# A change to a kernel

A Trainium2 kernel in raw Bass. Each change is traced through the code before it is run; then its result is given, and at the end why.

## The inputs

The reference program's inputs, by name, type and shape:

~~~text
x: float32 [4, 1024, 256]
ctx_1024: float32 [4, 154, 256]
fside_BxSxS2_0: float32 [4, 1024, 154]
L0_attn_cons_vec: float32 [16]
L0_attn_Wq: float32 [256, 256]
L0_attn_bq: float32 [256]
L0_attn_Wk: float32 [256, 256]
L0_attn_bk: float32 [256]
L0_attn_Wv: float32 [256, 256]
L0_attn_bv: float32 [256]
L0_attn_cg_W: float32 [256, 16]
L0_attn_cg_b: float32 [16]
L0_attn_am_W: float32 [16, 16]
L0_attn_am_b: float32 [16]
L0_attn_ca_Win: float32 [256, 768]
L0_attn_ca_bin: float32 [768]
L0_attn_ca_Wout: float32 [256, 256]
L0_attn_ca_bout: float32 [256]
L0_attn_mc_Win: float32 [256, 768]
L0_attn_mc_bin: float32 [768]
L0_attn_mc_Wout: float32 [256, 256]
L0_attn_mc_bout: float32 [256]
L0_attn_Wo: float32 [256, 256]
L0_attn_bo: float32 [256]
L0_xattn_Wq: float32 [256, 256]
L0_xattn_bq: float32 [256]
L0_xattn_Wk: float32 [256, 256]
L0_xattn_bk: float32 [256]
L0_xattn_Wv: float32 [256, 256]
L0_xattn_bv: float32 [256]
L0_xattn_Wo: float32 [256, 256]
L0_xattn_bo: float32 [256]
L0_xattn_distance_scaling: float32 []
L0_ffn_gate_w: float32 [256, 8]
L0_ffn_w_gate: float32 [8, 256, 512]
L0_ffn_w_up: float32 [8, 256, 512]
L0_ffn_w_down: float32 [8, 512, 256]
L0_ffn_ws_gate: float32 [256, 512]
L0_ffn_ws_up: float32 [256, 512]
L0_ffn_ws_down: float32 [512, 256]
~~~

## The kernel

This version passes the check below. Parts that the changes do not touch are left out, as marked.

~~~python
from collections import namedtuple
from contextlib import ExitStack
import concourse.bass as bass
from concourse import mybir
F32 = mybir.dt.float32
FR = mybir.dt.float32r
U32 = mybir.dt.uint32
I32 = mybir.dt.int32
ALU = mybir.AluOpType
ACT = mybir.ActivationFunctionType
AX = mybir.AxisListType
P = 128
B = 4
S = 1024
H = 256
KH = H // P
TOK = B * S
CH = 512
NT = CH // P
CPB = S // CH
NCH = TOK // CH
NH = 16
HD = H // NH
# ... lines 24 to 74 left out
def input_projections(nc, A, scr, ident):
    with ExitStack() as stack:
        k = Kit(nc, stack, "in")
        Q0, K0, G0, CQ, CK, V0, CV = (n * H for n in range(7))
# ... lines 79 to 81 left out
        amr = k.sb("amr", [HD + 2, NH])
        am = k.sb("am", [HD + 2, H])
        cons = k.sb("cons", [HD + 2, 1])
# ... lines 85 to 106 left out
        wcol = [G0, Q0, G0 + P, Q0 + P, K0, K0 + P, CQ, CQ + P, CK, CK + P]
# ... lines 108 to 122 left out
        def _(sp):
            for src, col in ((A["L0_attn_Wq"], Q0), (A["L0_attn_Wk"], K0), (A["L0_attn_Wv"], V0)):
# ... lines 125 to 135 left out
            sp.dma_start(amr[0:HD, :], A["L0_attn_am_W"]).then_inc(am_in, 16)
            sp.dma_start(amr[HD:HD + 1, :], A["L0_attn_am_b"].rearrange("(o n) -> o n", o=1)).then_inc(am_in, 16)
            sp.dma_start(amr[HD + 1:HD + 2, :], A["L0_attn_cg_b"].rearrange("(o n) -> o n", o=1)).then_inc(am_in, 16)
            sp.wait_ge(cons_set, 1)
            sp.dma_start(cons[0:HD, :], A["L0_attn_cons_vec"].rearrange("(p o) -> p o", o=1), allow_slow_non_contiguous=True).then_inc(cons_in, 16)
# ... lines 141 to 159 left out
            for n in range(4):
                sp.wait_ge(part_out[n], 16 * (1 + NCH * NS // 4))
# ... lines 162 to 164 left out
        def _(pool):
# ... lines 166 to 168 left out
            pool.memset(v16[:, :, :, :, HD:HD + 1], 1.0).then_inc(v_set, 1)
# ... lines 170 to 177 left out
        def _(pe):
# ... lines 179 to 183 left out
            def turn(i):
# ... lines 185 to 190 left out
            def chunk(i, hf, more):
                pe.wait_ge(xb_done, i + 2)
                la, lb = halves(xa[:, hf]), halves(xb[:, hf])
                for n in range(NB):
                    if n == TURN and more:
                        turn(i + 1)
# ... lines 197 to 210 left out
            turn(0)
# ... lines 212 to 215 left out
            for hf in range(CPB):
                chunk(NCH - CPB + hf, hf, hf == 0)
        @block.scalar
        def _(act):
# ... lines 220 to 248 left out
            for hf in range(CPB):
                chunk(NCH - CPB + hf, hf, 1 - hf)
        @block.vector
        def _(dve):
# ... lines 253 to 255 left out
            for kh in range(KH):
                dve.tensor_copy(raw[:, kh, G0:G0 + H].rearrange("p (h d) -> p h d", h=NH),
                                cg[:, kh].unsqueeze(2).broadcast_to([P, NH, HD])).then_inc(cg_done, 1)
            dve.wait_ge(am_in, 48)
            dve.tensor_copy(am[:].rearrange("p (h d) -> p h d", h=NH),
                            amr[:].unsqueeze(2).broadcast_to([HD + 2, NH, HD])).then_inc(am_done, 1)
# ... lines 262 to 273 left out
            def chunk(b, hf, more):
                i = CPB * b + hf
                for n in range(NB):
# ... lines 277 to 280 left out
                    if kinds[n] == "q":
# ... lines 282 to 285 left out
                        dve.scalar_tensor_tensor(out=t[:, s % 4], in0=pso[:, n % 2], scalar=bias[:, 0, j:j + 1],
                                                 in1=mod[:, j], op0=ALU.add, op1=ALU.mult).then_inc(ev_dve, 1)
# ... lines 288 to 299 left out
                    dve.tensor_tensor(v16[:, hf, tt, :, 0:HD], pso[:, n % 2, 0:H].rearrange("p (h d) -> p h d", h=NH),
# ... lines 301 to 321 left out
def attend_narrow(nc, scr, A, side):
    with ExitStack() as stack:
        k = Kit(nc, stack, "an")
        ONE, LAST = 4 * HD, P
# ... lines 326 to 361 left out
        def _(sp):
            def load(G, slot):
                sp.wait_ge(pv_done, PV0 + NSTEP * (G - NG + 1))
                for r, (qp, kp) in enumerate(((0, 0), (0, 1), (1, 0), (1, 1))):
                    for dst, src, part in ((qs, scr["q"], qp), (ks, scr["k"], kp)):
                        sp.dma_start(dst[r * HD:(r + 1) * HD, slot].bitcast(F32),
                                     src[part, bass.ds(G * GH * HD, GH * HD)].rearrange("(j d) n -> d j n", j=GH))\
# ... lines 369 to 499 left out
        def _(act):
            def group(b, g):
                G = b * NG + g
                for s in range(NSTEP):
                    for j in range(GH):
# ... lines 505 to 507 left out
                        act.activation(probs[:, s % 2, j], pst[:, (GH * s + j) % RING], ACT.Exp, scale=HD ** -0.5).then_inc(exp_done, 1)
# ... lines 509 to 518 left out
        def _(dve):
# ... lines 520 to 525 left out
            def finish(G, hq, first):
                dve.wait_ge(mx_done, 2 + NM * G + (hq + 1) * NM // CPB)
                dve.tensor_scalar(mneg[:, 0:GH * NT], m1[:, hq], -1.0, None, ALU.mult).then_inc(m_chain, 1)
# ... lines 529 to 566 left out
def wide_attentions(nc, A, scr, ident):
    with ExitStack() as stack:
# ... lines 569 to 571 left out
        NKIND = B * NP
        NGR = 2 * NKIND
        SLOT = 3
        NSTEP = CPB * KC
        STEPS = NGR * NSTEP
# ... lines 577 to 579 left out
        BLOCKS = NGR * CPB
# ... lines 581 to 599 left out
        W0, Q0, K0, V0, Y0 = 0, H, 2 * H, 3 * H, 2 * H
# ... lines 601 to 618 left out
        names = ("filled_q", "filled_k", "mneg_set", "ones_set", "mx_ready", "mx_done", "m_chain", "m_ready", "row_moved",
                 "st_ready", "exp_done", "pv_done", "acc_out", "pg_ready", "pg_free",
                 "w_in", "w_hi", "w_lo", "w_scaled", "small_in", "bo_done", "sel_set", "sel_made", "sel_done", "rs_zero",
# ... lines 622 to 625 left out
        (filled_q, filled_k, mneg_set, ones_set, mx_ready, mx_done, m_chain, m_ready, row_moved,
         st_ready, exp_done, pv_done, acc_out, pg_ready, pg_free,
         w_in, w_hi, w_lo, w_scaled, small_in, bo_done, sel_set, sel_made, sel_done, rs_zero,
# ... lines 629 to 642 left out
        HALF = NM // CPB
        def units(G, s):
            if G == 0 and s < HALF // 2:
                return range(HALF + 2 * s, HALF + 2 * s + 2)
            if G == NGR - 1:
                return range(0)
            at = HALF // 2 if G == 0 else 0
            over = NSTEP - at
            done = [min(NM, -(-max(0, x - at) * NM // over)) for x in (s, s + 1)]
            return range(NM + done[0], NM + done[1])
        def begin(kind, c):
# ... lines 654 to 661 stand in the diff
                for what, steps in plan.items():
                    for n, s in enumerate(steps):
                        work.setdefault(begin(kind, c) + s, []).append((kind, what, c, n))
        for x in range(BLOCKS):
            work.setdefault(KC * (x + 1) + 1, []).insert(0, ("attend", "sums", x, 0))
        END = max(work) + 4
        nth = {unit: n for n, unit in enumerate(unit for x in sorted(work) for unit in work[x])}
        queries = {unit[0:1] + unit[2:]: n for n, unit in enumerate(u for u in nth if u[1] == "query")}
        prepared = {begin(kind, c) - 2: (kind, c) for kind in ("joint", "norm") for c in range(NCH)}
        def at(x):
            return work.get(x, [])
        def past(kind, what, c, n):
            return nth[kind, what, c, n] + 1
        def before(kind, c):
            return ("joint", c - 1) if kind == "joint" else ("norm", c - 1) if c else ("joint", NCH - 1)
# ... lines 677 to 680 left out
        def raw_weights(ncols):
            return raw[:, 0:KH * ncols].rearrange("p (k n) -> p k n", k=KH)
# ... lines 683 to 690 left out
        def buffers(kind, c):
            return final if (kind, c) == ("norm", NCH - 1) else usual
        def turned(c):
            return (za[:], zb[:]) if c < NCH - 2 else split(ks0[:, 1]) if c == NCH - 2 else split(qs0[:, 1])
        def number(kind, c):
            return c + (NCH if kind == "norm" else 0)
# ... lines 697 to 715 left out
        def loadv(eng, G):
            m, g = source(G)
            b, pair = divmod(g, NP)
            eng.dma_start(vs[:, G % SLOT], scr[m + "v"][b * S:(b + 1) * S, pair * P:(pair + 1) * P]
                          .rearrange("(c p) n -> p c n", p=P)).then_inc(loadedv[G % SLOT], 16)
        block = stack.enter_context(nc.Block())
        @block.sync
        def _(sp):
            def load_first(G):
                for n in range(4):
                    load0(sp, G, n)
            def load_second(G):
                for n in range(2):
                    load1(sp, G, n)
# ... lines 730 to 748 left out
            def prepare(kind, c):
                b, hf = divmod(c, CPB)
                tok = slice(hf * CH, (hf + 1) * CH)
                m = "c" if kind == "joint" else "m"
                last = NP * b + NP + (0 if kind == "joint" else NKIND)
                sp.wait_ge(ev_out[hf], 48 * last)
                u = buffers(kind, c)
                sp.dma_start(den[:], scr[m + "den"][b * BH:(b + 1) * BH, tok].rearrange("x (k n) -> x k n", n=ND)).then_inc(den_in, 16)
                if u is final:
                    sp.wait_ge(pv_done, STEPS)
                elif number(kind, c):
                    earlier = before(kind, c)
                    sp.wait_ge(pg_ready, past(earlier[0], "mix", earlier[1], KH - 1))
                    sp.wait_ge(zb_done, KH * number(kind, c))
                sp.dma_start(u.c64, scr[m + "out"][b * H:(b + 1) * H, tok].rearrange("(c p) n -> p c n", p=P))\
                    .then_inc(c_last if u is final else c_in, 16)
                if number(kind, c):
                    sp.wait_ge(comb_out, 16 * min(number(kind, c), NCH))
                else:
                    sp.wait_ge(self_out, 32)
                if kind == "joint":
                    craw_v = scr["craw"].rearrange("(x r) n -> x r n", r=AH)
                    for n in range(KH):
                        sp.dma_start(a[:, n], craw_v[b * NH + n * NH // KH:b * NH + (n + 1) * NH // KH, 0:HD, tok]).then_inc(a_in, 16)
                else:
                    sp.dma_start(u.a, scr["comb"][b * H:(b + 1) * H, tok].rearrange("(c p) n -> p c n", p=P))\
                        .then_inc(a_last if u is final else a_in, 16)
                sp.wait_ge(recip_lo, number(kind, c) + 1)
                for part in range(2):
                    sp.dma_start(scr["rwide"][part, b * BH:(b + 1) * BH, tok].rearrange("x (k n) -> x k n", n=ND), recip[:, part])\
                        .then_inc(recip_out, 16)
                sp.wait_ge(recip_out, 32 * number(kind, c) + 32)
                if kind == "joint":
                    sp.wait_ge(rs_zero, 1)
                if number(kind, c):
                    earlier = before(kind, c)
                    sp.wait_ge(pg_ready, past(earlier[0], "narrow" if earlier[0] == "joint" else "wide", earlier[1], KH - 1))
                for part in range(2):
                    if kind == "joint":
                        sp.dma_start(rs[32 * part:32 * part + NH].bitcast(F32), scr["rself"][part, b * NH:(b + 1) * NH, tok]).then_inc(rs_in, 16)
                    sp.dma_start(rs[32 * part + NH:32 * part + NH + BH].bitcast(F32), scr["rwide"][part, b * BH:(b + 1) * BH, tok])\
                        .then_inc(rs_in, 16)
            def load_residual(c):
                u = buffers("norm", c)
                if u is final:
                    sp.wait_ge(pv_done, STEPS)
                elif c:
                    sp.wait_ge(pg_free, past("norm", "out", c - 1, NT - 1))
                else:
                    sp.wait_ge(mv_out, 16 * NCH)
                sp.dma_start(u.v64, A["x"].rearrange("b s h -> (b s) h")[c * CH:(c + 1) * CH].rearrange("(t p) h -> p t h", p=P))\
                    .then_inc(x_last if u is final else x_in, 16)
            def store_query(kind, c, n):
                b, hf = divmod(c, CPB)
                q = queries[kind, c, n]
                name = ("mq", "mk")[n // KH] if kind == "joint" else "xq"
                sp.wait_ge(pg_free, past(kind, "query", c, n))
                sp.dma_start(scr[name][:, b * H + n % KH * P:b * H + (n % KH + 1) * P, hf * CH:(hf + 1) * CH].rearrange("a p n -> p a n"),
                             buffers(kind, c).ab[:, q % ABR]).then_inc(ab_out[q % ABR], 16)
            def store_joined(c):
                b, hf = divmod(c, CPB)
                sp.wait_ge(pg_free, past("joint", "mix", c, KH - 1))
                sp.dma_start(scr["comb"][b * H:(b + 1) * H, hf * CH:(hf + 1) * CH].rearrange("(c p) n -> p c n", p=P), a[:])\
                    .then_inc(comb_out, 16)
            def store_values(c):
                sp.wait_ge(pg_free, past("joint", "value", c, NT - 1))
                sp.dma_start(scr["mv"][c * CH:(c + 1) * CH].rearrange("(t p) c -> p t c", p=P), v64[:]).then_inc(mv_out, 16)
            def store_norm(c):
                sp.wait_ge(x1_done, NT * c + NT)
                sp.dma_start(scr["x1"][c * CH:(c + 1) * CH].rearrange("(t p) h -> p t h", p=P), buffers("norm", c).x1).then_inc(x1_out, 16)
            def joint_weights():
                sp.dma_start(raw_weights(4 * H)[:, :, W0:W0 + H], A["L0_attn_ca_Wout"].rearrange("(k p) n -> p k n", p=P)).then_inc(w_in, 16)
                sp.dma_start(raw_weights(4 * H)[:, :, Q0:Q0 + 3 * H], A["L0_attn_mc_Win"].rearrange("(k p) n -> p k n", p=P)).then_inc(w_in, 16)
# ... lines 822 to 829 left out
                sp.dma_start(x1[:].rearrange("p t h -> p (t h)")[:, 0:NSELF], craw_v[:, HD].rearrange("x (k n) -> x k n", n=NSELF)).then_inc(self_in, 16)
            def norm_weights():
                for r in range(ABR):
                    sp.wait_ge(ab_out[r], 16 * 4 * NCH // ABR)
                for first, name in ((W0, "L0_attn_mc_Wout"), (Q0, "L0_xattn_Wq"), (Y0, "L0_attn_Wo")):
                    sp.dma_start(raw_weights(3 * H)[:, :, first:first + H], A[name].rearrange("(k p) n -> p k n", p=P)).then_inc(w_in, 16)
            load_first(0)
            load_second(0)
            loadv(sp, 0)
# ... lines 839 to 848 stand in the diff
                    store(CPB * G - 1)
                    if G == NKIND + 2:
                        norm_weights()
                j, o = G - 2, G - 2 - NKIND
                if 1 <= j <= NCH:
                    store_values(j - 1)
                if o >= 0:
                    load_residual(o)
                if o >= 1:
                    for n in range(KH):
                        store_query("norm", o - 1, n)
                if 0 <= j < NCH:
                    store_joined(j)
                if G + 1 < NGR:
# ... lines 863 to 869 left out
                if 0 <= j < NCH:
                    for n in range(4):
                        store_query("joint", j, n)
                if 0 <= j + 1 < NCH:
                    prepare("joint", j + 1)
                elif 0 <= o + 1 < NCH:
                    prepare("norm", o + 1)
                if o >= 0:
                    store_norm(o)
                if G + 1 < NGR:
# ... lines 880 to 889 stand in the diff
                    store_query("norm", c, n)
                if c == NCH - 2:
                    store_norm(NCH - 1)
            for qh in range(CPB):
                sp.wait_ge(ev_out[qh], 48 * NGR)
            for r in range(ABR):
                sp.wait_ge(ab_out[r], 16 * (len(queries) // ABR))
            sp.wait_ge(comb_out, 16 * NCH)
            sp.wait_ge(mv_out, 16 * NCH)
            sp.wait_ge(x1_out, 16 * NCH)
# ... lines 900 to 916 left out
        def _(pool):
            def split_weights(done, src, first, kh):
                part = slice(first, first + H)
                pool.tensor_copy(w[:, 0, kh, part], src[:, kh, part]).then_inc(w_hi, 1)
                pool.wait_ge(w_hi, done + 1)
                pool.tensor_tensor(w[:, 1, kh, part], src[:, kh, part], w[:, 0, kh, part].bitcast(F32), ALU.subtract).then_inc(w_lo, 1)
            links = [0]
            def link(instruction):
                instruction.then_inc(chain, 1)
                links[0] += 1
                pool.wait_ge(chain, links[0])
            def slopes(c):
                pool.wait_ge(mv_done, NT * c + NT)
                if c:
# ... lines 931 to 937 stand in the diff
                    link(pool.tensor_tensor(rstd[:], rstd[:], half[:], ALU.mult))
                pool.sem_inc(rstd_done, 1)
            for slot in range(2):
                pool.memset(qs1[BHD:P, slot].bitcast(F32), 0.0).then_inc(filled_q, 1)
            pool.memset(self32[:], 1.0).then_inc(sel_made, 1)
            pool.wait_ge(sel_made, 1)
            selector_steps(pool, self32, ((0, HD, 0), (0, HD, P), (NH, BHD, 0), (NH, BHD, P)), sel_made)
            pool.wait_ge(filled_q, 2)
            for x in range(END):
                if x < STEPS:
                    add_up(pool, 1, x)
                if x == NSTEP // 2:
                    pool.wait_ge(small_in, 16 * 7)
                    pool.tensor_scalar(bo[:, 0], boraw[:, 0], CAUSAL_W, None, ALU.mult).then_inc(bo_done, 1)
                    pool.tensor_scalar(bo[:, 1], boraw[:, 1], META_W, None, ALU.mult).then_inc(bo_done, 1)
                    pool.tensor_scalar(bias[:, 2], bias[:, 2], HD ** -0.5, None, ALU.mult).then_inc(bo_done, 1)
                    pool.wait_ge(w_in, 32)
                if NSTEP // 2 < x <= NSTEP // 2 + 8:
                    n = x - NSTEP // 2 - 1
                    split_weights(n, raw_weights(4 * H), n // KH * H, n % KH)
                if x == begin("norm", 0) + 2:
# ... lines 959 to 977 stand in the diff
                    if kind == "norm" and what == "mix" and n == KH - 1:
                        pool.wait_ge(*((x_last, 16) if u is final else (x_in, 16 * c + 16)))
                        pool.tensor_tensor(u.v64[:], u.v64[:], obias[:].unsqueeze(1).broadcast_to([P, NT, H]), ALU.add).then_inc(xo_done, 1)
        @block.tensor
        def _(pe):
            def maxima(G, n):
# ... lines 984 to 1029 left out
            def glue(kind, what, c, n):
# ... lines 1031 to 1039 left out
                    for j in range(HP):
                        last = pe.matmul(dst[j * ONES:(j + 1) * ONES], ones[:], sums[:, c % CPB, j], start=True, stop=True)
                    last.then_inc(pg_ready, 1)
                elif what == "wide":
                    pe.wait_ge(sel_done, 2)
                    pe.wait_ge(rs_in, 64 * (c + 1) if kind == "joint" else 64 * NCH + 32 * (c + 1))
                    pe.matmul(dst, sel[:, KH + n], rs[:], start=True, stop=True).then_inc(pg_ready, 1)
# ... lines 1047 to 1053 stand in the diff
                elif what == "query":
# ... lines 1055 to 1067 stand in the diff
                    mm3(pe, dst[:, 0:H], [b.za[:, x, tok] for x in range(KH)], [b.zb[:, x, tok] for x in range(KH)],
                        [w[:, 0, x, first:first + H] for x in range(KH)], [w[:, 1, x, first:first + H] for x in range(KH)])\
                        .then_inc(pg_ready, 1)
                elif what == "turn":
                    pe.wait_ge(x1_done, NT * c + NT)
                    for tt in range(NT):
                        last = pe.transpose(dst[:, tt * P:(tt + 1) * P], b.x1[:, tt, n * P:(n + 1) * P], ident[:])
# ... lines 1075 to 1080 left out
            for x in range(END):
# ... lines 1082 to 1085 left out
                for kind, what, c, n in at(x):
                    glue(kind, what, c, n)
        @block.scalar
        def _(act):
# ... lines 1090 to 1094 left out
            def answer(kind, what, c, n):
                u = nth[kind, what, c, n]
                b = buffers(kind, c)
                if what == "query":
# ... lines 1099 to 1102 left out
                    if kind == "norm" and c == 0:
                        act.wait_ge(w_lo, 14)
                    elif kind == "joint" and c == 0:
                        act.wait_ge(w_lo, 8)
                    by = bias[:, n // KH, n % KH:n % KH + 1] if kind == "joint" else bias[:, 2, n:n + 1]
                    act.activation(b.ab[:, q % ABR, 0].bitcast(FR), pg[:, u % 2], ACT.Identity, bias=by).then_inc(hi_done, 1)
                elif what == "turn":
                    act.wait_ge(pg_ready, u + 1)
                    act.activation(turned(c)[0][:, n], pg[:, u % 2], ACT.Copy).then_inc(xa_done, 1)
            def follow(kind, what, c, n):
                i = number(kind, c)
                b = buffers(kind, c)
                if what == "wide":
                    act.wait_ge(pg_free, past(kind, what, c, n))
                    if i and b is usual:
                        earlier = before(kind, c)
                        act.wait_ge(pg_ready, past(earlier[0], "mix", earlier[1], KH - 1))
                    act.activation(b.cna[:, n], b.c64[:, n], ACT.Copy).then_inc(cna_done, 1)
                    if kind == "norm":
                        act.wait_ge(*((a_last, 16) if b is final else (a_in, 32 * NCH + 16 * c + 16)))
                        act.activation(b.a[:, n], b.a[:, n], ACT.Identity, bias=bo[:, 1, n:n + 1], scale=1.0 - META_W).then_inc(rb_done, 1)
                elif what == "narrow":
                    act.wait_ge(pg_free, past(kind, what, c, n))
                    act.activation(a[:, n], a[:, n], ACT.Identity, bias=bo[:, 0, n:n + 1]).then_inc(rb_done, 1)
                elif what == "mix":
                    act.wait_ge(pg_free, past(kind, what, c, n))
                    if i > NCH and b is usual:
                        act.wait_ge(pg_ready, past("norm", "query", c - 1, KH - 1))
                    elif i and b is usual:
                        act.wait_ge(pg_ready, past("joint", "value", i - 1, NT - 1))
                    act.activation(b.za[:, n], b.a[:, n], ACT.Copy).then_inc(za_done, 1)
            act.wait_ge(mneg_set, 1)
            for x in range(END):
                if x == NSTEP:
                    act.wait_ge(bo_done, 3)
                for kind, what, c, n in at(x - 1):
                    answer(kind, what, c, n)
                for kind, what, c, n in at(x - 2):
                    follow(kind, what, c, n)
                if x < STEPS:
# ... lines 1143 to 1145 left out
                            if j == 0:
                                act.wait_ge(pv_done, x - RING + 1)
                            act.wait_ge(sum_done[j], adds_of(x - RING))
                        act.activation(probs[:, x % RING, j], pst[:, j], ACT.Exp, scale=BHD ** -0.5).then_inc(exp_done, 1)
                    if x % KC == 1 and x > KC:
                        copy_out(x // KC - 1)
# ... lines 1152 to 1160 stand in the diff
                            load0(act, G + 2, s // 2 - 3)
                        if s == 14:
                            loadv(act, G + 2)
                elif x == STEPS:
                    copy_out(BLOCKS - 1)
        @block.vector
        def _(dve):
# ... lines 1168 to 1176 left out
            def finish(G, hq):
# ... lines 1178 to 1180 left out
                dve.tensor_scalar(mneg[:, 0:HP * NT], m1[:, hq, 0], -1.0, None, ALU.mult).then_inc(m_chain, 1)
# ... lines 1182 to 1187 left out
            def answer(kind, what, c, n):
# ... lines 1189 to 1197 left out
                elif what == "wide":
                    dve.wait_ge(*((c_last, 16) if b is final else (c_in, 16 * i + 16)))
                    dve.tensor_tensor(b.c64[:, n], b.c64[:, n], src, ALU.mult).then_inc(pg_free, 1)
                elif what == "narrow":
                    dve.wait_ge(a_in, 32 * c + 32)
                    dve.scalar_tensor_tensor(out=a[:, n], in0=a[:, n], scalar=1.0 - CAUSAL_W, in1=src, op0=ALU.mult, op1=ALU.mult)\
                        .then_inc(pg_free, 1)
                elif what == "mix":
                    dve.wait_ge(rb_done, KH * i + n + 1)
                    dve.scalar_tensor_tensor(out=b.a[:, n], in0=src, scalar=CAUSAL_W if kind == "joint" else META_W, in1=b.a[:, n],
                                             op0=ALU.mult, op1=ALU.add).then_inc(pg_free, 1)
                elif what == "query":
                    q = queries[kind, c, n]
                    by = bias[:, n // KH, n % KH:n % KH + 1] if kind == "joint" else bias[:, 2, n:n + 1]
# ... lines 1212 to 1214 left out
                elif what == "value":
# ... lines 1216 to 1220 left out
                elif what == "out":
                    if n == 0:
                        dve.wait_ge(xo_done, c + 1)
                        if c and b is usual:
                            dve.wait_ge(x1_out, 16 * c)
                            dve.wait_ge(pg_ready, past("norm", "turn", c - 1, KH - 1))
# ... lines 1227 to 1231 left out
                elif what == "turn":
# ... lines 1233 to 1241 left out
            def normalise(c):
                dve.wait_ge(rstd_done, c + 1)
                x1 = buffers("norm", c).x1
                for n in range(NT):
                    dve.tensor_scalar(x1[:, n], x1[:, n], mv[:, n, 0:1], rstd[:, n:n + 1], ALU.subtract, ALU.mult).then_inc(x1_done, 1)
# ... lines 1247 to 1266 left out
            for x in range(END):
                for kind, what, c, n in at(x - 1):
# ... lines 1269 to 1274 left out
                for kind, what, c, n in at(x - 1):
                    if what == "out" and n == NT - 1:
                        deviations(c)
                for kind, what, c, n in at(x - 2):
                    if what == "wide":
# ... lines 1280 to 1283 left out
                for kind, what, c, n in at(x - 3):
# ... lines 1285 to 1302 left out
def project_and_norm(nc, A, scr, ident, cross, keep=None):
    with ExitStack() as stack:
        k = Kit(nc, stack, "pc" if cross else "ps")
        NR, width = (NH, HD) if cross else (BH, BHD)
        NW = H if cross else 3 * H
        Y0, W0, Q0 = 0, H, 2 * H
# ... lines 1309 to 1351 left out
        def _(sp):
            if cross:
                craw_v = scr["craw"].rearrange("(x r) n -> x r n", r=AH)
                sp.dma_start(den[:], craw_v[:, HD].rearrange("x (k n) -> x k n", n=NDEN)).then_inc(den_in, 16)
            else:
                sp.dma_start(den[:], scr["cden"].rearrange("x (k n) -> (x k) n", n=NDEN)).then_inc(den_in, 16)
            sp.dma_start(raw[:, :, Y0:Y0 + H], A[wname].rearrange("(k p) n -> p k n", p=P)).then_inc(w_in, 16)
            sp.dma_start(obias[:], rows(A["L0_xattn_bo" if cross else "L0_attn_bo"])).then_inc(small_in, 16)
            if not cross:
                sp.dma_start(raw[:, :, W0:W0 + H], A["L0_attn_mc_Wout"].rearrange("(k p) n -> p k n", p=P)).then_inc(w_in, 16)
                sp.dma_start(raw[:, :, Q0:Q0 + H], A["L0_xattn_Wq"].rearrange("(k p) n -> p k n", p=P)).then_inc(w_in, 16)
# ... lines 1363 to 1369 left out
            def load(b, hf):
                sp.wait_ge(pb_done, 4 * b + 4)
                cols = slice(hf * CH, (hf + 1) * CH)
                if cross:
                    for c in range(KH):
                        sp.dma_start(c64[:, hf, c], craw_v[bass.ds(b * NH + c * NH // KH, NH // KH), 0:HD, cols])\
# ... lines 1376 to 1388 left out
            def load_residual(b, hf):
                sp.wait_ge(x1_done, NT * (2 * b + hf) + NT)
                sp.dma_start(xt[:, hf], residual[bass.ds(b * S + hf * CH, CH)].rearrange("(t p) h -> p t h", p=P))\
                    .then_inc(res_in[hf], 16)
            def batch(b, ahead):
                if cross and ahead >= 1:
                    for hf in range(CPB):
                        load_residual(b + 1, hf)
# ... lines 1397 to 1400 left out
                for hf in range(CPB):
                    if not cross:
# ... lines 1403 to 1405 left out
                        if ahead >= 1:
                            load_residual(b + 1, hf)
# ... lines 1408 to 1424 left out
            for hf in range(CPB):
                if not cross:
                    load_joined(0, hf)
                load_residual(0, hf)
# ... lines 1429 to 1443 left out
        def _(pool):
# ... lines 1445 to 1449 left out
            def mix(b, hf):
# ... lines 1451 to 1453 left out
            def batch(b, more):
# ... lines 1455 to 1460 left out
                if more:
                    for hf in range(CPB):
                        mix(b + 1, hf)
# ... lines 1464 to 1467 left out
            if not cross:
                for hf in range(CPB):
                    mix(0, hf)
# ... lines 1471 to 1474 left out
        def _(pe):
# ... lines 1476 to 1484 left out
            def mix(b, hf):
# ... lines 1486 to 1488 left out
                for c in range(KH):
                    w = slice(W0 + c * P, W0 + (c + 1) * P)
                    mm3(pe, pw[:, c], halves(wa, w), halves(wb, w), [cna[:, hf, x] for x in range(KH)],
                        [cnb[:, hf, x] for x in range(KH)]).then_inc(pw_ready, 1)
            def normalise(b, hf):
# ... lines 1494 to 1501 left out
                for tt in range(NT):
                    pe.wait_ge(y_done, NT * i + tt + 1)
                    tok = slice(tt * P, (tt + 1) * P)
                    mm3(pe, po[:, tt % 2, 0:H], [x[:, tok] for x in la], [x[:, tok] for x in lb],
                        halves(wa, slice(Y0, Y0 + H)), halves(wb, slice(Y0, Y0 + H))).then_inc(y_ready, 1)
            def turn(b, hf):
# ... lines 1508 to 1515 left out
            def queries(b, hf):
                i = 2 * b + hf
                pe.wait_ge(xb_done, i + 2)
                for n in range(KH):
                    pe.wait_ge(t_done, KH * i + n + 1)
                    w = slice(Q0 + n * P, Q0 + (n + 1) * P)
                    mm3(pe, po[:, n], halves(wa, w), halves(wb, w), halves(xa[:, hf]), halves(xb[:, hf])).then_inc(po_ready, 1)
            def batch(b, more):
# ... lines 1524 to 1529 left out
                for hf in range(CPB):
                    if more and not cross:
                        mix(b + 1, hf)
                    turn(b, hf)
# ... lines 1534 to 1537 left out
            if not cross:
                for hf in range(CPB):
                    mix(0, hf)
# ... lines 1541 to 1544 left out
        def _(act):
# ... lines 1546 to 1557 left out
            def mix(b, hf):
# ... lines 1559 to 1569 left out
            def turn(b, hf):
# ... lines 1571 to 1573 left out
            def queries(b, hf):
                i = 2 * b + hf
                for s in range(KH):
                    act.wait_ge(po_ready, KH * i + s + 1)
                    act.wait_ge(b_done, KH * i + s + 1)
                    act.activation(t[:, hf, s], po[:, s], ACT.Identity, bias=small[:, 1, s:s + 1], scale=HD ** -0.5)\
                        .then_inc(t_done, 1)
            def batch(b, more):
# ... lines 1582 to 1586 left out
                for hf in range(CPB):
                    if more and not cross:
                        mix(b + 1, hf)
                    turn(b, hf)
# ... lines 1591 to 1594 left out
            if not cross:
                for hf in range(CPB):
                    mix(0, hf)
# ... lines 1598 to 1601 left out
        def _(dve):
# ... lines 1603 to 1619 left out
            if not cross:
                dve.wait_ge(small_in, 48)
                dve.tensor_scalar(small[:, 0], small_raw[:, 0], META_W, None, ALU.mult).then_inc(small_done, 1)
                dve.tensor_scalar(small[:, 1], small_raw[:, 1], HD ** -0.5, None, ALU.mult).then_inc(small_done, 1)
# ... lines 1624 to 1628 left out
            def spread_sums(b):
                for hf in range(CPB):
                    dve.wait_ge(raw_in[hf], 16 * RAWS * (b + 1))
                for hf in range(CPB):
                    for n in range(KH):
                        dve.wait_ge(pb_ready, 2 * (2 * b + hf) + n + 1)
                        dve.tensor_tensor(cn[:, hf, n], c64[:, hf, n], pb[:, n], ALU.mult).then_inc(pb_done, 1)
# ... lines 1636 to 1639 left out
            def mix(b, hf):
                i = 2 * b + hf
                for c in range(KH):
                    dve.wait_ge(mixed, 4 + KH * i + c + 1)
                    dve.wait_ge(pw_ready, KH * i + c + 1)
                    dve.scalar_tensor_tensor(out=z[:, hf, c], in0=pw[:, c], scalar=META_W, in1=z[:, hf, c],
                                             op0=ALU.mult, op1=ALU.add).then_inc(z_done, 1)
            def normalise(b):
# ... lines 1648 to 1667 left out
                for n in range(NB):
                    dve.tensor_scalar(x1[:, n // NT, n % NT], res[:, n], mv[:, n, 0:1], rstd[:, n:n + 1], ALU.subtract, ALU.mult)\
                        .then_inc(x1_done, 1)
            def turn(b, hf):
# ... lines 1672 to 1686 left out
            def batch(b, more):
# ... lines 1688 to 1692 left out
                for hf in range(CPB):
                    if more and not cross:
                        mix(b + 1, hf)
                    turn(b, hf)
# ... lines 1697 to 1702 left out
            if not cross:
                for hf in range(CPB):
                    mix(0, hf)
# ... lines 1706 to 1708 left out
def context_projections(nc, A, scr, ident, dist, distF, distT):
    with ExitStack() as stack:
# ... lines 1711 to 1724 left out
        names = ("zeroed", "ones_set", "wa_done", "w_done", "s_chain", "ln_done", "scaled", "px_ready", "xa_done",
                 "xb_done", "k_ready", "t_done", "a_done", "b_done", "v_ready", "v_done", "pd_ready", "pd_act", "pd_dve",
                 "stored", "rounded")
        (zeroed, ones_set, wa_done, w_done, s_chain, ln_done, scaled, px_ready, xa_done, xb_done, k_ready, t_done, a_done,
# ... lines 1729 to 1756 left out
        def _(pool):
# ... lines 1758 to 1764 left out
            pool.memset(v16[0:E2, :, :, HD:HD + 1], 1.0).then_inc(ones_set, 1)
# ... lines 1766 to 1768 left out
            for b in range(B):
                pool.wait_ge(scaled, b + 1)
# ... lines 1771 to 1773 left out
        def _(pe):
# ... lines 1775 to 1796 left out
            for n, (b, e, hq) in enumerate(d_units):
                pe.wait_ge(scaled, b + 1)
# ... lines 1799 to 1824 left out
        def _(dve):
# ... lines 1826 to 1836 left out
            dve.tensor_scalar(negated[:], scaling[:], -1.0, None, ALU.mult).then_inc(s_chain, 1)
# ... lines 1838 to 1840 left out
            for b in range(B):
                dve.wait_ge(ln_done, b + 1)
                dve.tensor_scalar(dist[:, b], dist[:, b], nabs[:, 0:1], None, ALU.mult).then_inc(scaled, 1)
# ... lines 1844 to 1848 left out
            for n in range(NE_):
                dve.wait_ge(v_ready, n + 1)
                dve.tensor_tensor(v16[0:E2, n, :, 0:HD], po[0:E2, n % 2, 0:H].rearrange("p (h d) -> p h d", h=NH),
# ... lines 1852 to 1857 left out
def attend_cross(nc, scr, ident, distF, distT):
    with ExitStack() as stack:
        k = Kit(nc, stack, "ac")
        HP = 2
        ONE, MROW = 4 * HD, P - 1
# ... lines 1863 to 1892 left out
        def _(sp):
            def load(G):
# ... lines 1895 to 1897 left out
                rows_ = slice(G * GH * HD, (G + 1) * GH * HD)
                for r, (qp, kp) in enumerate(((0, 0), (0, 1), (1, 0), (1, 1))):
                    at = slice(r * HD, (r + 1) * HD)
                    sp.dma_start(qs[at, slot].bitcast(F32), scr["xq"][qp, rows_].rearrange("(j d) n -> d j n", j=GH))\
                        .then_inc(loaded[slot], 16)
                    sp.dma_start(ks[at, slot].rearrange("p j e n -> p j (e n)").bitcast(F32),
# ... lines 1904 to 2079 left out
NX = 10
def route(nc, A, scr, ident, xa, xb, acc, other, slot, which, until, w):
    with ExitStack() as stack:
# ... lines 2083 to 2098 left out
        after = k.sb("after", [P, NTILE, NE])
# ... lines 2100 to 2139 left out
        def _(pe):
            def turn(c):
# ... lines 2142 to 2148 left out
            for c in range(NCH):
# ... lines 2150 to 2153 left out
                if c >= 1:
                    turn(c - 1)
            turn(NCH - 1)
# ... lines 2157 to 2161 left out
        def _(act):
            for c in range(NCH):
# ... lines 2164 to 2170 left out
        def _(dve):
# ... lines 2172 to 2178 left out
            def pick_first(src, high, onehot):
                link(dve.tensor_reduce(high[:], src[:], AX.X, ALU.max))
                link(dve.tensor_tensor(equal[:], src[:], over(high), ALU.is_equal))
                link(dve.tensor_tensor(ranked[:], equal[:], rank[:].unsqueeze(1).broadcast_to(grid), ALU.mult))
# ... lines 2183 to 2193 left out
            for c in range(NCH):
                dve.wait_ge(t_ready, c + 1)
                dve.tensor_copy(logits[:, c * NT:(c + 1) * NT], pt[:, c % 2, 0:NT]).then_inc(t_done, 1)
            dve.wait_ge(t_done, NCH)
# ... lines 2198 to 2202 left out
            link(dve.tensor_tensor(prob[:], prob[:], over(total), ALU.mult))
            dve.wait_ge(rank_set, NE)
            pick_first(prob, high1, first)
            link(dve.scalar_tensor_tensor(out=masked[:], in0=first[:], scalar=-2.0, in1=prob[:], op0=ALU.mult, op1=ALU.add))
# ... lines 2207 to 2211 left out
            link(dve.tensor_tensor(acc[:, :, H + 1], high1[:], total[:], ALU.mult))
            link(dve.tensor_tensor(other[:, :, 1], high2[:], total[:], ALU.mult))
            dve.wait_ge(c_ready, 1)
            link(dve.tensor_copy(within[:], counted[:, 1]))
            link(dve.tensor_tensor_scan(running[:].rearrange("p e t -> p (e t)"), restart[:].rearrange("p e t -> p (e t)"),
                                        within[:].rearrange("p e t -> p (e t)"), 0.0, ALU.mult, ALU.add))
# ... lines 2218 to 2221 left out
            link(dve.tensor_tensor_scan(end[:], plain[:], blocks[:], 0.0, ALU.mult, ALU.add))
# ... lines 2223 to 2236 left out
def run_experts(nc, scr, ident, xa, xb, acc, other, slot, which, until, w, moved, out):
    with ExitStack() as stack:
# ... lines 2239 to 2247 left out
        ROUNDS = (NTILE - 1) // NX - 1
# ... lines 2249 to 2259 left out
        py = k.ps("py", [P, BT, CH])
# ... lines 2261 to 2347 left out
        def _(pe):
# ... lines 2349 to 2379 left out
            def turn(i, buf, uses):
# ... lines 2381 to 2420 left out
            at = offset(e)
# ... lines 2422 to 2441 left out
            at = tiles(NX * ROUNDS, ROUNDS, NX)
# ... lines 2443 to 2511 left out
        def _(dve):
            def product(u, buf):
                dve.wait_ge(gated_done, u + 3)
                dve.wait_ge(u_ready, u + 1)
                dve.tensor_tensor(hid[:, buf], gated[:, buf], pu[:, buf], ALU.mult).then_inc(hid_done, 1)
# ... lines 2517 to 2547 left out
            def slopes(q):
                dve.wait_ge(std_done, q + 1)
                dve.reciprocal(rstd[:, q % 2], std[:, q % 2]).then_inc(rstd_done, 1)
                dve.wait_ge(rstd_done, q + 1)
                for n in range(BT):
                    dve.scalar_tensor_tensor(out=lean[:, q % 2, n:n + 1], in0=mv[:, q % 2, n, 0:1], scalar=-1.0,
                                             in1=rstd[:, q % 2, n:n + 1], op0=ALU.mult, op1=ALU.mult).then_inc(lean_done, 1)
# ... lines 2555 to 2656 left out
~~~

## The check

Each version is built for the chip and then run in the instruction-level simulator with its race detector on. The run must end, and the outputs must be finite and agree with the reference within bounds. A version can fail by a data race, a semaphore race, a deadlock, NaN or inf, wrong values, a read of memory that it has not written, or a refusal by the build. The simulator fills memory that was never written with NaN and refuses most reads of bytes that still belong to an earlier tile.

## Change 1, to the kernel above

~~~diff
--- before.py
+++ after.py
@@ -654,8 +654,8 @@
             if kind == "joint":
                 return NSTEP * (c + 2)
             return NSTEP * (c + 2 + NKIND) if c < NCH - 1 else NSTEP * (NCH + NKIND) + LAG
-        JOINT = dict(wide=(2, 2), narrow=(3, 3), mix=(5, 6), query=(9, 10, 11, 12), value=(13, 14, 15, 16))
-        NORM = dict(wide=(2, 2), mix=(5, 6), out=(9, 10, 11, 12), turn=(16, 17), query=(19, 20))
+        JOINT = dict(wide=(2, 2), narrow=(3, 3), mix=(6, 7), query=(10, 11, 12, 13), value=(14, 14, 15, 15))
+        NORM = dict(wide=(3, 3), mix=(6, 7), out=(10, 10, 11, 11), turn=(16, 17), query=(20, 21))
         work = {}
         for c in range(NCH):
             for kind, plan in (("joint", JOINT), ("norm", NORM)):
@@ -839,10 +839,6 @@
             max_row(0, 0)
             load_first(1)
             max_row(0, 1)
-            load_second(1)
-            loadv(sp, 1)
-            load_first(2)
-            loadv(sp, 2)
             joint_weights()
             for G in range(NGR):
                 if G:
@@ -880,10 +876,10 @@
                     max_row(G + 1, 1)
             store(BLOCKS - 1)
             load_residual(NCH - 2)
+            prepare("norm", NCH - 1)
+            load_residual(NCH - 1)
             for n in range(KH):
                 store_query("norm", NCH - 3, n)
-            prepare("norm", NCH - 1)
-            load_residual(NCH - 1)
             store_norm(NCH - 2)
             for c in (NCH - 2, NCH - 1):
                 for n in range(KH):
@@ -931,7 +927,7 @@
                     pool.wait_ge(x1_done, NT * c)
                 link(pool.tensor_scalar(ve[:], mv[:, :, 1], EPS, None, ALU.add))
                 link(pool.tensor_scalar(rstd[:].bitcast(I32), ve[:].bitcast(I32), -0.5, float(0x5f3759df), ALU.mult, ALU.add))
-                for _ in range(4):
+                for _ in range(3):
                     link(pool.tensor_tensor(half[:], rstd[:], rstd[:], ALU.mult))
                     link(pool.tensor_tensor(half[:], half[:], ve[:], ALU.mult))
                     link(pool.tensor_scalar(half[:], half[:], -0.5, 1.5, ALU.mult, ALU.add))
@@ -959,19 +955,19 @@
                     pool.wait_ge(w_in, 32 + 48)
                     pool.wait_ge(pg_ready, past("joint", "value", NCH - 1, NT - 1))
                     for n in range(2 * KH):
-                        if n >= KH:
-                            scaled = raw_weights(3 * H)[:, n % KH, Q0:Q0 + H]
-                            pool.tensor_scalar(scaled, scaled, HD ** -0.5, None, ALU.mult).then_inc(w_scaled, 1)
-                            pool.wait_ge(w_scaled, n % KH + 1)
-                        split_weights(8 + n, raw_weights(3 * H), (W0, Q0)[n // KH], n % KH)
+                        split_weights(8 + n, raw_weights(3 * H), (W0, Y0)[n // KH], n % KH)
                 if x == begin("norm", 0) + 4:
                     for n in range(KH):
-                        split_weights(12 + n, raw_weights(3 * H), Y0, n)
+                        scaled = raw_weights(3 * H)[:, n, Q0:Q0 + H]
+                        pool.tensor_scalar(scaled, scaled, HD ** -0.5, None, ALU.mult).then_inc(w_scaled, 1)
+                        pool.wait_ge(w_scaled, n + 1)
+                        split_weights(12 + n, raw_weights(3 * H), Q0, n)
+                for kind, what, c, n in at(x - 1):
+                    if what == "out" and n == NT - 1:
+                        slopes(c)
                 for kind, what, c, n in at(x - 2):
                     i = number(kind, c)
                     u = buffers(kind, c)
-                    if what == "out" and n == NT - 1:
-                        slopes(c)
                     if what == "mix":
                         pool.wait_ge(za_done, KH * i + n + 1)
                         pool.tensor_tensor(u.zb[:, n], u.a[:, n], u.za[:, n].bitcast(F32), ALU.subtract).then_inc(zb_done, 1)
@@ -1047,7 +1043,7 @@
                 elif what == "narrow":
                     pe.matmul(dst, sel[:, n], rs[:], start=True, stop=True).then_inc(pg_ready, 1)
                 elif what == "mix":
-                    pe.wait_ge(w_lo, 8 if kind == "joint" else 12)
+                    pe.wait_ge(w_lo, 8 if kind == "joint" else 10)
                     pe.wait_ge(cnb_done, KH * i + KH)
                     mm3(pe, dst, [cols(0, x, W0 + n * P) for x in range(KH)], [cols(1, x, W0 + n * P) for x in range(KH)],
                         [b.cna[:, x] for x in range(KH)], [b.cnb[:, x] for x in range(KH)]).then_inc(pg_ready, 1)
@@ -1055,13 +1051,14 @@
                     if kind == "joint":
                         pe.wait_ge(zb_done, KH * i + KH)
                     else:
+                        pe.wait_ge(w_lo, 14)
                         pe.wait_ge(pg_free, past("norm", "turn", c, KH - 1))
                     xa, xb = (za, zb) if kind == "joint" else turned(c)
                     mm3(pe, dst, [cols(0, x, Q0 + n * P) for x in range(KH)], [cols(1, x, Q0 + n * P) for x in range(KH)],
                         [xa[:, x] for x in range(KH)], [xb[:, x] for x in range(KH)]).then_inc(pg_ready, 1)
                 elif what in ("value", "out"):
                     if what == "out":
-                        pe.wait_ge(w_lo, 14)
+                        pe.wait_ge(w_lo, 12)
                         pe.wait_ge(zb_done, KH * i + KH)
                     first = V0 if what == "value" else Y0
                     tok = slice(n * P, (n + 1) * P)
@@ -1152,9 +1149,11 @@
                     G, s = divmod(x, NSTEP)
                     if G and s == 2:
                         act.wait_ge(pv_done, NSTEP * G)
-                    if G and s in (2, 4) and G + 1 < NGR:
+                    if x == 1:
+                        loadv(act, 1)
+                    if s in (2, 4) and G + 1 < NGR:
                         load1(act, G + 1, s // 2 - 1)
-                    if G and G + 2 < NGR:
+                    if G + 2 < NGR:
                         if s == 6:
                             needs(act, G + 2)
                         if s in (6, 8, 10, 12):
~~~

### Trace

1. The hunks in order.
- Plan: `JOINT` mix, query and value and `NORM` wide, mix, out and query get new steps. This moves `work`, `nth` and the two-slot `pg[:, u % 2]`.
- SP prologue: `load_second(1)`, `loadv(sp, 1)`, `load_first(2)` and `loadv(sp, 2)` go (that is `qs1`/`ks1`, `vs`, `qs0`/`ks0`).
- SP tail: `prepare("norm", 7)` and `load_residual(7)` move ahead of the stores of norm 5's queries.
- `slopes`: four Newton rounds become three (`rstd`, `half`, `chain`).
- Pool: the split order becomes W0, Y0, then Q0 (`w`, `raw`, `w_hi`, `w_lo`, `w_scaled`); `slopes` runs from `at(x - 1)`.
- PE waits on `w_lo`: mix 10, out 12, norm query 14.
- ACT: takes over the removed loads in group 0.

2. Sizes. NCH = 8. With KC = 8 and NP = 2, NSTEP = 16, NKIND = 8, NGR = 16 and STEPS = 256. Joint c begins at 16(c+2), norm c at 16(c+10). Norm 6 begins at 256 and norm 7 at 256+LAG. The value of LAG is left out.

3. Does the new split order match the new waits? Joint leaves `w_lo` at 8. At x = 162 the loop n = 0..3 takes `(W0, Y0)[n // KH]`: W0 brings `w_lo` to 10, Y0 to 12. At x = 164 Q0 brings it to 14. Mix reads W0 and waits 10, out reads Y0 and waits 12, query reads Q0 and waits 14. `w_hi` waits run 9..14 with `done` = 8..13, and `w_scaled` waits 1, 2 after one increment each. Scaling precedes each Q0 split. All three agree.

4. Are the old joint weights overwritten too early? Y0 = 2H covers K0 of the joint set. The split first waits `pg_ready, past("joint", "value", NCH - 1, NT - 1)`. That unit is at step 144+15 = 159, so PE reaches it before needing a norm weight, and every joint query precedes it. Raw is also reused: ACT's first norm query waits `w_lo` 14, still the last split. A DVE out of norm 0 waits `xo_done`, which Pool issues at x = 169, after the splits of 164. Closed.

5. Can a doubled unit stall `pg`? The wait on `pg_free` is in omitted lines; a two-slot ring needs the unit two back freed. Joint value at 14, 14: the second needs query 3 (step 13), freed by DVE at x = 14. At 15, 15 the pair needs the two of step 14, freed at DVE x = 15. Norm out at 10, 10, in norms 0 to 5: the second needs sums of step 9, freed at x = 10. Each of these depends on an earlier PE step only, the same shape as `wide=(2, 2)` after sums at step 1. No cycle in these.

6. Producer order inside a norm chunk. Wide 3, 3 is answered by DVE at 4; ACT follows at 5 (`cna`, `rb_done`), and DVE's `at(x - 2)` work is at 5. PE mix at 6 waits `cnb_done`. DVE mix at 7 and 8 needs `rb_done`, given at 5. ACT `za` is at 8, 9; Pool `zb` at 8, 9; PE out at 10. `xo_done` comes from Pool at 9; DVE out is at 11. Joint query at 10 needs Pool's step 9. Closed.

7. Norm query at 20, 21 crosses into the next chunk at its +4, +5. The next wide is at +3 and mix at +6. `za` of the next chunk is written by ACT at +8 after `past("norm", "query", c - 1, KH - 1)`, which PE passes at +5. Index waits go through `nth`, so they move with the plan.

8. Joint query n = 3 is now answered at x = 14, and `prepared` is also at begin-2, step 14 of the group. SP's `store_query("joint", j, 3)` stands before `prepare("joint", j + 1)`, which issues the `den` load. Does DVE wait for `den` before freeing query 3? In DVE's loop the first statement after `for x in range(END):` is `for kind, what, c, n in at(x - 1):`; its body is left out, but a reciprocal placed after that loop has query 3 already answered. ACT's `hi_done` is likewise first in ACT's x = 14 apart from the `x == NSTEP` wait. No cycle in what is printed, though the margin is gone.

9. `slopes` two steps earlier. Out n = 3 at 11 gives Pool x = 12, waiting `mv_done`; DVE runs `deviations` from `at(x - 1)`, also x = 12. Pool's `add_up(pool, 1, x)` precedes slopes, so exps are not starved. DVE at 12 needs `xo_done` from Pool's 9 only. The wait `x1_done, NT * c` still guards `rstd` and stands before its rewrite. For norm 7 it needs `x1_done` 28, from chunk 6, earlier in DVE's order.

10. Three Newton rounds: the constant gives about 3.4e-2 relative error at worst. Rounds give about 1.8e-3, 4.7e-6, then below fp32 rounding. The VectorE integer trick's fp32 rounding costs some tens of units in 2^23, harmless. `links[0]` counts itself. Values hold.

11. Group 0 loads on ACT. `loadv(act, 1)` is issued at x = 1, needed from group 1 on. `load1(act, 1, 0/1)` goes at x = 2, 4. Could PE's `maxima(1, ...)` need it sooner, with ACT's exp behind PE? `units(0, s)` reaches group 1 at `HALF // 2`. In groups G >= 1, `units(G, 0)` already runs the first maxima of G+1 before ACT issues `load1(G + 1)` at s = 2, 4, so those do not need it. By s = 4 group 0 has done ceil of NM(5-at)/(16-at), no more than the 5NM/16 rounded up of later groups. Group 0 is never ahead, so no new deadlock.

12. `load0(act, 2, n)` at s = 6, 8, 10, 12 gives n = 0..3, and `loadv(act, 2)` at 14. `vs` slot 2 is unused before. `qs1` slot 1 is unused by group 0, so the missing `pv_done` wait at G = 0 guards nothing. All DMAs (4 + 2 + 1 per group) are still issued once: group 0 whole and group 1's `load_first` by SP, the rest by ACT. `needs(act, 2)` is left out; nothing printed shows it unsatisfiable at x = 6.

13. SP tail. `prepare("norm", 7)` waits `ev_out` 48·16, `pv_done` 256, `comb_out`, `recip_lo` 16 (DVE at 254+LAG), `recip_out` 512 and `pg_ready` of wide 6 (PE at 259). None needs norm 5's query store, unless an `ab` slot does: queries 42, 43 belong to norm 5, and norm 6's are at 276, 277, well after 254+LAG for a modest LAG. The old order made `den` wait for the query answer, now at 262; the move removes that cycle risk. Final buffers are guarded by `pv_done`, and `ev_out` includes the denominators that follow the last sums. `den`, `recip` and `rs` keep their own waits.

14. `store_norm(6)` also waits later, but norm 7 uses `final` and skips the `x1_out` wait. Final `ab_out`, `mv_out` and `x1_out` totals are unchanged, as is `len(queries)` = 48.

15. Weighing: no fault follows from the printed lines. The riskiest new access is PE's norm mix reading `w` W0 after only `w_lo` 10, closed by `(W0, Y0)[n // KH]` putting both W0 halves first. Residual risk lies in the omitted `needs`, LAG and DVE's place for the reciprocal. The forecast is a pass.

Verdict before the run: it passes the check (chance of passing: 83 in 100).

### Result

The version passed the check. It also gave the right result on a Trainium2 chip.

## Why change 1 passed

A near version deadlocked:

~~~text
DeadlockException: Deadlock detected!
simulate(): machine quiescent with 9 timeline(s) still parked — deadlock:
  Core 0: SP waits for DVE, DVE waits for SP.
  The program has branches, so an instruction said to be still to come may never run.
  Core 0: SP is stuck at I-9283 (DMACopy, kernel.py:806): wj_pg_free (Sem180) is 217 and must be >= 218. DVE I-20688 (TensorScalarPtr, kernel.py:1212) would add 1, but comes 5 instructions after I-20680, where DVE is stuck; 22 more instructions would add to it.
[cut]
~~~

From that version to this one:

~~~diff
--- before.py
+++ after.py
@@ -877,8 +877,8 @@
             store(BLOCKS - 1)
             load_residual(NCH - 2)
+            prepare("norm", NCH - 1)
+            load_residual(NCH - 1)
             for n in range(KH):
                 store_query("norm", NCH - 3, n)
-            prepare("norm", NCH - 1)
-            load_residual(NCH - 1)
             store_norm(NCH - 2)
             for c in (NCH - 2, NCH - 1):
~~~

The easiest place to break was the SP tail. The plan moves norm `query` from `(19, 20)` to `(20, 21)`. Norm 5 begins at 240, so DVE answers its second query at step 262 instead of 261. `store_query` waits for that answer with `sp.wait_ge(pg_free, past(kind, "query", c, n))`.

The near version kept those stores ahead of `prepare("norm", NCH - 1)`. Its run shows `wj_pg_free` at 217 with 218 needed. With 22 increments still to follow that one, the total is 240 (8·14 + 8·12 + 32), so SP was parked on norm 5's second query, the first already answered. DVE was stuck at I-20680, before the answer I-20688. The printed part of the message does not name DVE's semaphore. Likely it waited for a load that `prepare` issues, such as `den`, which SP could not reach.

In this version `prepare` and `load_residual(NCH - 1)` come first, and none of their printed waits needs norm 5's second query answer. The original kernel had the near version's order; its queries ran one step earlier, which likely put the answer ahead of DVE's wait.

The rule comes from the code and the message: an engine executes its waits in program order, so a store that waits for DVE may not stand before a load that DVE needs first.

The trace in hindsight. The forecast was right. Step 13 decided it: it saw that the old order made `den` wait for the query answer at 262 and that the move removes the cycle. Step 10 is false in "The VectorE integer trick's fp32 rounding": the line is `pool.tensor_scalar`, so it runs on Pool; the result settles that three rounds meet the bounds. Step 14 is false in "`store_norm(6)` also waits later": before and after the change it follows the same three items, norm 5's query stores, `prepare("norm", NCH - 1)` and `load_residual(NCH - 1)`; what moves later in SP's order is the query stores. Step 8 rested on the left-out place of DVE's denominator work, step 12 on the left-out `needs`, and step 13 on LAG. The pass settles that these do not deadlock here.

To carry over. When a plan moves a consumer's step later, recheck every in-order queue with a store that waits for that consumer and stands ahead of a load it needs. Check the separately written tail as well as the main loop.
